# A change to a kernel

A Trainium2 kernel in raw Bass. Each change is traced through the code before it is run; then its result is given, and at the end why.

## The inputs

The reference program's inputs, by name, type and shape:

~~~text
x: float32 [64, 32, 256]
cond_2048: float32 [64, 256]
L0_cond_W_ih: float32 [256, 768]
L0_cond_W_hh: float32 [256, 768]
L0_cond_b_ih: float32 [768]
L0_cond_b_hh: float32 [768]
L0_attn_Wq: float32 [2048, 256]
L0_attn_Wk: float32 [2048, 256]
L0_attn_Wv: float32 [2048, 256]
L0_attn_Wo: float32 [256, 2048]
L0_attn_gq: float32 [128]
L0_attn_gk: float32 [128]
L0_cond2_b: float32 [256]
L0_ffn_w_gate: float32 [1024, 256]
L0_ffn_w_up: float32 [1024, 256]
L0_ffn_w_down: float32 [256, 1024]
L0_ffn_ln_weight: float32 [1024]
L1_cond_W_emb: float32 [256, 512]
L1_cond_b_emb: float32 [512]
L1_cond_g_norm: float32 [256]
L1_cond_W_qkv: float32 [256, 768]
L1_cond_g_q: float32 [16]
L1_cond_g_k: float32 [16]
L1_cond_W_out: float32 [256, 256]
L1_attn_gamma: float32 [256]
L1_attn_Wq: float32 [256, 2048]
L1_attn_Wkv: float32 [256, 256]
L1_attn_Wo: float32 [2048, 256]
L1_ffn_w_fc: float32 [1024, 256]
L1_ffn_w_proj: float32 [256, 1024]
~~~

## The kernel

This version passes the check below. Parts that the changes do not touch are left out, as marked.

~~~python
from contextlib import ExitStack
import numpy as np
import concourse.bass as bass
from concourse import mybir
F32 = mybir.dt.float32
BF16 = mybir.dt.bfloat16
I32 = mybir.dt.int32
ALU = mybir.AluOpType
ACT = mybir.ActivationFunctionType
AX = mybir.AxisListType
P = 128
B, T, D = 64, 32, 256
KD = D // P
H, HD = 16, 128
CD = 16
F = 1024
KF = F // P
GB = P // T
NA = 8
HALF = 2
BA = B // NA
TA = BA * T
GA = TA // P
# ... lines 24 to 51 left out
        self.sem, self.per_trip, self.n = sem, per_trip, 0
# ... lines 53 to 61 left out
def layers(nc, io, out):
    with ExitStack() as ctx:
# ... lines 64 to 76 left out
        h_all = sb("h_all", [P, KD, B, T])
# ... lines 78 to 82 left out
        w_big = sb("w_big", [P, 4, KD * H * HD])
        gru_mem = sb("gru_mem", [P, 2 * H * TA])
# ... lines 85 to 88 left out
        x1_late = w_big[:, 2, 3328:3840].rearrange("p (g n) -> p g n", g=GA)
        x2 = w_big[:, 2, 2048:2560].rearrange("p (g n) -> p g n", g=GA)
# ... lines 91 to 93 left out
        down_q = ffn_mem[:, 2 * F:3 * F].bitcast(BF16).rearrange("p (k n) -> p k n", k=KF)
        ln_row = ffn_mem[:, 3 * F:4 * F]
        fc_t = ffn_mem[:, 0:2 * F].rearrange("p (k n) -> p k n", k=KD)
        proj_t = ffn_mem[:, 2 * F:4 * F].rearrange("p (k n) -> p k n", k=KF)
# ... lines 98 to 103 left out
        def bank(b):
            return psum[:, b, :]
# ... lines 106 to 113 left out
        def carve(area, n):
            o = carve_at[0]
            carve_at[0] += n
            return area[:, o:o + n]
# ... lines 118 to 132 left out
        w5_tmp = [area.rearrange("p (j n) -> p j n", j=GROUP) for area in
# ... lines 134 to 136 left out
        late = W5_PARTS[-1][0]
        rest = work[:, 0:RC]
        rest_abs = work[:, 12800:12800 + RC]
        rest_tmp = [w_big[:, 2, u * GROUP * RC:(u + 1) * GROUP * RC].rearrange("p (j n) -> p j n", j=GROUP) for u in range(2)]
# ... lines 141 to 144 left out
        def w5_piece(q):
            return gru_mem[:, (q - late) * PC:(q - late + 1) * PC] if q >= late else w5[:, q * PC:(q + 1) * PC]
# ... lines 147 to 160 left out
        head_ss = work[:, 9216:9216 + TA]
        p_rows = work[:, 9728:10240]
        att_t = work[:, 10240:10752].rearrange("p (e i) -> p e i", i=T)
        o_t = gru_mem[:, 0:H * TA].rearrange("p (h n) -> p h n", h=H)
# ... lines 165 to 174 left out
        def hidden_bufs(area):
            return (area[:, 0:1024], area[:, 1024:2048], area[:, 2048:2560].bitcast(BF16),
                    area[:, 2560:3072].bitcast(BF16).rearrange("p (f n) -> p f n", f=KF), area[:, 3072:4096])
        hid_of = [hidden_bufs(gru_mem[:, 4096:8192]), hidden_bufs(w_big[:, 3, :])]
        y_max, y_scale, gate_a, up_a = (stats[:, 320 + 4 * j:320 + 4 * j + GA] for j in range(4))
        h_ss, h_ms, h_r, h_max, h_rc, h_f, *h_as = (stats[:, 336 + j:337 + j] for j in range(6 + GA))
        w_all = w_big[:, :, :].rearrange("p w n -> p (w n)")
# ... lines 182 to 212 left out
        xl_t = work[:, 9216:9728].rearrange("p (k n) -> p k n", k=KD)
        k_rot = work[:, 9728:10240].rearrange("p (s n) -> p s n", s=2)
        mask_bf = sb("mask_bf", [P, T], BF16)
        p1_t = work[:, 10496:11520].rearrange("p (g n) -> p g n", g=GA)
        r_att = work[:, 11520:12544].rearrange("p (g e j) -> p g e j", g=GA, j=T)
        q_cos = gru_mem[:, 0:4096].rearrange("p (h n) -> p h n", h=H)
        q_sin = gru_mem[:, 4096:8192].rearrange("p (h n) -> p h n", h=H)
        w5_back = [h_all.rearrange("p k b t -> p (k b t)")[:, n * 512:(n + 1) * 512] for n in range(7)] + [w_emb[:, 512:1024]]
        x3_buf = work[:, 12544:13056].rearrange("p (g n) -> p g n", g=GA)
# ... lines 222 to 228 stand in the diff
            (sem(n) for n in ("const_in", "gru_in", "steps_in", "emb_in", "raw_in", "w5_in", "wqk_in", "wv_in", "wo_in", "x_in",
                                      "x2_out", "v_in"))
        v_out = [sem(f"v_out{j}") for j in range(2)]
        v_sum, v_kept = tally("v_sum", 0), tally("v_kept", 0)
        const_on = tally("const_on", 0)
        raw_sum_on, raw_sum_all, prep_step = tally("raw_sum_on", 0), tally("raw_sum_all", 0), tally("prep_step", 0)
        ternary_on = tally("ternary_on", 0)
        shr_top = tally("shr_top", NG)
        shr_pre, shr_raised, shr_cut, rest_on, sq_on, w5_based, w5_on, shr_err, in_step, out_step = \
# ... lines 238 to 265 left out
        wa_in, wb_in, w_out_in, xc_in, xr_in, y_out = (sem(n) for n in ("wa_in", "wb_in", "w_out_in", "xc_in", "xr_in", "y_out"))
# ... lines 267 to 281 left out
        x3_turned, xt2_on, conv2_on, fc_sum, relu_on, h2_on, res_on, pj_sum, y_on = \
            (tally(n, k) for n, k in (
                ("x3_turned", 1), ("xt2_on", 1), ("conv2_on", 2 * T), ("fc_sum", KF), ("relu_on", KF), ("h2_on", KF),
                ("res_on", 1), ("pj_sum", 1), ("y_on", 1)))
        c_step, r_step = tally("c_step", 26), tally("r_step", 11)
        block = ctx.enter_context(nc.Block())
        def x1_of(c):
            return x1 if c % 2 else x1_late
        def hid_bufs(c):
            return hid_of[isinstance(c, int) and c == NA - 1]
        def o1_of(c):
            return o1_first if isinstance(c, int) and c == 0 else o1_t
        def rows_of(c):
            return first_rows if isinstance(c, int) and c == 0 else x_c
# ... lines 296 to 302 stand in the diff
            return 2 if isinstance(c, int) and c == 0 else 4
        def cqk_bank(c, g):
            return 3 - g if isinstance(c, int) and c == 0 else 5
        def cv_out(c, g):
            return bank(2 if isinstance(c, int) and c == 0 else 4)[:, g * D:(g + 1) * D]
        def pj_out(c, g):
            return bank(6 + g)[:, 0:D] if isinstance(c, int) and c == NA - 1 else bank(6)[:, g * D:(g + 1) * D]
        def own_squares(c):
            return isinstance(c, int) and c >= NA - 2
        def co_bank(c):
            return 2 if isinstance(c, int) and c == 0 else 6
        def cw_bank(c):
            return 5 if isinstance(c, int) and c == 0 else 7
# ... lines 316 to 323 left out
        def _(sp):
# ... lines 325 to 335 left out
            sp.dma_start(w_big[:, 2, :], io["Wv"]).then_inc(wv_in, 16)
            for j, src in enumerate(("Wq", "Wk")):
                sp.dma_start(w_big[:, j, :], io[src]).then_inc(wqk_in, 16)
            sp.dma_start(w_big[:, 3, :], io["Wo"]).then_inc(wo_in, 16)
# ... lines 340 to 345 left out
            def store_w5(n):
# ... lines 347 to 350 left out
                sp.dma_start(w5_dram[:, begin * PC:end * PC], gru_mem[:, 0:(end - begin) * PC] if begin == late else
# ... lines 352 to 355 left out
            with sp.Fori(0, 10) as pair:
                store_values(pair)
            store_w5(0)
            with sp.Fori(0, 4) as before:
# ... lines 360 to 378 left out
            def chunk(i, tail, ffn):
                if tail:
                    store_x2(i - 2)
                if ffn:
# ... lines 383 to 413 left out
            with sp.Fori(0, NA - 3) as last:
                chunk(last + 2, True, True)
            last_chunk(NA - 1)
            sp.wait_ge(x2_on.sem, GA * NA)
            sp.dma_start(out[:, GA * (NA - 1):GA * NA, :], x2).then_inc(y_out, 16)
            sp.wait_ge(y_out, 16)
            sp.dma_start(x_r, out[:, 0:GA, :]).then_inc(xr_in, 16)
# ... lines 421 to 423 left out
            def load_r(c):
                sp.wait_ge(x3_on.sem, c * GA)
                sp.dma_start(x_r, out[:, bass.ds(c * GA, GA), :]).then_inc(xr_in, 16)
            def store(c):
                sp.wait_ge(y_on.sem, c + 1)
                sp.dma_start(out[:, bass.ds(c * GA, GA), :], y_buf).then_inc(y_out, 16)
# ... lines 430 to 432 left out
            with sp.Fori(0, NA - 4) as c:
# ... lines 434 to 441 left out
            for g in range(GA):
                sp.wait_ge(y_on.sem, NA + g)
                sp.dma_start(out[:, GA * (NA - 1) + g:GA * (NA - 1) + g + 1, :], y_buf[:, g:g + 1, :]).then_inc(y_out, 16)
            sp.wait_ge(y_out, (NA + 2) * 16)
        @block.tensor
        def _(pe):
# ... lines 448 to 466 left out
            def value_tile(pair, n, parts=range(KD)):
# ... lines 468 to 472 left out
                for k in parts:
                    for j in range(2):
                        mm = pe.matmul(bank(4 + n)[j * B:(j + 1) * B, :], h_all[:, k, :, 2 * pair + j],
                                       w_big[:, 2, k * H * HD + n * 512:k * H * HD + (n + 1) * 512],
# ... lines 477 to 508 left out
            def qk_tiles(i, u, tiles):
                for n in tiles:
                    index, s, pair = (2 * i + u) * TILES + n, n % 2, n // 2
                    if not (isinstance(index, int) and index < 2):
                        pe.wait_ge(proj_kept.sem, index - 1)
                    for o in range(HP):
                        at = (u * HU + pair * HP + o) * HD
                        for k in range(KD):
                            mm = pe.matmul(bank(n % 2)[:, o * TA:(o + 1) * TA],
                                           w_big[:, s, k * H * HD + at:k * H * HD + at + HD],
# ... lines 519 to 521 left out
            def square_sums(unit, pair):
                pe.wait_ge(proj_kept.sem, unit * TILES + 2 * pair + 2)
                if pair == 0 and not (isinstance(unit, int) and unit == 0):
                    pe.wait_ge(ms_on.sem, unit)
                for s in range(2):
                    for o in range(HP):
                        r = slice((2 * s + o) * T, (2 * s + o + 1) * T)
                        mm = pe.matmul(bank(2)[r, 0:TA], picks[:, PAIRS - 1 - pair:PAIRS - 1 - pair + T],
                                       sq[:, pair % 2 * 2 + s, o * TA:(o + 1) * TA],
                                       start=(pair == 0), stop=(pair == PAIRS - 1))
                mm.then_inc(pick_sum.sem, 1)
            def turn_squares(unit):
                pe.wait_ge(ss_kept.sem, unit + 1)
                for g in range(GA):
                    mm = pe.transpose(bank(2)[:, TA + g * P:TA + (g + 1) * P], head_ss[:, g * P:(g + 1) * P], ident[:])
# ... lines 537 to 570 left out
            def down_turn(c, g):
# ... lines 572 to 576 left out
                for f in range(KF):
                    mm = pe.transpose(bank_bf(6)[:, f * P:(f + 1) * P], hid_q[:, f * P:(f + 1) * P], ident_bf[:])
                mm.then_inc(hq_turned.sem, 1)
            def down(c, g):
# ... lines 581 to 585 left out
                for f in range(KF):
                    mm = pe.matmul(bank(7)[:, 0:D], hq_t[:, f, :], down_q[:, f, :], start=(f == 0), stop=(f == KF - 1))
                mm.then_inc(down_sum.sem, 1)
            def turn_x1(c):
                pe.wait_ge(x1_on.sem, GA * c + GA)
                for k in range(KD):
                    for g in range(GA):
                        mm = pe.transpose(bank(3)[:, k * TA + g * P:k * TA + (g + 1) * P],
# ... lines 594 to 602 left out
            def turn_yq(c):
                pe.wait_ge(yq_on.sem, c + 1)
                for k in range(KD):
                    for g in range(GA):
                        mm = pe.transpose(bank_bf(7)[:, k * TA + g * P:k * TA + (g + 1) * P],
                                          yq[:, g * D + k * P:g * D + (k + 1) * P], ident_bf[:])
                mm.then_inc(yq_turned.sem, 1)
            def residual(c, groups, heads=range(H)):
                for g in groups:
                    for h in heads:
                        mm = pe.matmul(wo_out(c, g), o_t[:, h, g * P:(g + 1) * P],
                                       w_big[:, 3, h * D:(h + 1) * D], start=(h == 0), stop=(h == H - 1))
                    if heads[-1] == H - 1:
                        mm.then_inc(wo_sum.sem, 1)
            def chunk(i):
                c = i - 1
                first, tail, ffn = i == 0, i >= 2, i >= 1
# ... lines 620 to 627 left out
                if ffn:
# ... lines 629 to 635 left out
                if ffn:
# ... lines 637 to 644 left out
                if ffn:
# ... lines 646 to 669 left out
                if ffn:
# ... lines 671 to 676 left out
                if ffn:
# ... lines 678 to 752 left out
            def turn_w5(tiles):
                for n in tiles:
# ... lines 755 to 759 left out
            def cond_qk(c, g):
                if g == 0 and not (isinstance(c, int) and c < 2):
# ... lines 762 to 802 left out
            def q_heads(c, heads):
                for h in heads:
                    if h == 2:
                        pe.wait_ge(v1_on.sem, c + 1)
                    elif h == 3:
                        pe.wait_ge(kr_on.sem, c + 1)
                    elif h >= 4:
                        pe.wait_ge(q_on.sem, H * c + h - 3)
                    for k in range(KD):
                        mm = pe.matmul(bank((h + 2) % 4)[:, 0:TA], wq1[:, k, h * HD:(h + 1) * HD], xl_t[:, k, :],
                                       start=(k == 0), stop=(k == KD - 1))
                    mm.then_inc(qh_sum.sem, 1)
# ... lines 815 to 829 left out
                    if n >= 4:
                        pe.wait_ge(o1_on.sem, BA * c + n - 3)
                    rows = slice(b * T, (b + 1) * T)
                    pe.matmul(bank((2 + n) % 4), v1[rows, g, :], p1_t[rows, g, :], start=True, stop=True)\
                        .then_inc(pv1_sum.sem, 1)
            def rot_project(c, g, heads):
                pe.wait_ge(o1_on.sem, BA * c + (BA if g else GB))
                for h in heads:
                    mm = pe.matmul(bank(wo1_bank(g))[:, 0:D], o1_of(c)[:, h, g * P:(g + 1) * P], wo1[:, h, :],
# ... lines 839 to 850 stand in the diff
                for k in range(KD):
                    for g in range(GA):
                        mm = pe.transpose(dst[:, k * TA + g * P:k * TA + (g + 1) * P], src[:, g, k * P:(k + 1) * P], ident[:])
                return mm
            def turn_x3(c):
                pe.wait_ge(x3_on.sem, GA * c + GA)
                channels_first(bank(7), ffn1(c)[0]).then_inc(x3_turned.sem, 1)
            def turn_rows(c):
                pe.wait_ge(xn_on.sem, c + 1)
                if not (isinstance(c, int) and c == 0):
                    pe.wait_ge(cz_on.sem, GA * c)
                channels_first(bank(row_bank(c)), xn).then_inc(xn_turned.sem, 1)
            def pj(c, groups):
                if 0 in groups:
                    pe.wait_ge(h2_on.sem, KF * c + KF)
                for g in groups:
                    for f in range(KF):
                        mm = pe.matmul(pj_out(c, g), h2_t[:, f, g * P:(g + 1) * P], proj_t[:, f, :],
                                       start=(f == 0), stop=(f == KF - 1))
                    if isinstance(c, int) and c == NA - 1:
                        mm.then_inc(pj_sum.sem, 1)
                if GA - 1 in groups and not (isinstance(c, int) and c == NA - 1):
                    mm.then_inc(pj_sum.sem, 1)
            def chunk1(i, cond, rot, ffn, prep, late):
                ci, ni = i + 1, i - 1
                begun = isinstance(i, int) and i == 0
                e = NA - 1
# ... lines 878 to 885 stand in the diff
                    pe.wait_ge(xnt_on.sem, ci + 1)
                    cond_qk(ci, 0)
                if ffn and rot:
                    turn_x3(ni)
                if rot:
                    pe.wait_ge(xlt_on.sem, i + 1)
                    for j in range(2):
                        for k in range(KD):
                            mm = pe.matmul(bank(1)[:, j * TA:(j + 1) * TA], w_kv[:, k, j * HD:(j + 1) * HD], xl_t[:, k, :],
                                           start=(k == 0), stop=(k == KD - 1))
                    mm.then_inc(kv_sum.sem, 1)
                if begun:
# ... lines 898 to 901 left out
                if rot:
# ... lines 903 to 907 left out
                    q_heads(i, range(0, 2))
                if cond:
                    cond_v(ci)
                if begun:
                    q_heads(i, range(2, 4))
                    turn_yq(e)
                    q_heads(i, range(4, 6))
                    pe.wait_ge(yqt_on.sem, e + 1)
                    gate_up(e, 0)
                    q_heads(i, range(6, 9))
# ... lines 918 to 924 stand in the diff
                if begun:
                    gate_up(e, 2)
                    q_heads(i, range(10, 13))
                    gate_up(e, 3)
                    cond_scores(ci, 0)
                    cond_turn(ci, 1)
                    q_heads(i, range(13, H))
                    down_turn(e, 0)
                    rot_scores(i, 0)
# ... lines 934 to 940 left out
                    rot_project(i, 0, range(0, 8))
                    pe.wait_ge(x2_on.sem, NA * GA)
                else:
                    if rot:
                        q_heads(i, range(10, 15))
                    if cond:
                        cond_scores(ci, 0)
                    if rot:
                        q_heads(i, (15,))
                    if cond:
                        cond_turn(ci, 1)
                    if rot:
# ... lines 953 to 956 left out
                    if late:
                        pj(ni - 1, (0,))
                    if rot:
                        rot_outputs(i, 0)
                    if late:
                        pj(ni - 1, (1,))
                    if rot:
                        rot_outputs(i, 1)
                        rot_project(i, 0, range(0, 8))
                if cond:
                    if late:
                        pe.wait_ge(y_on.sem, ni)
                    cond_outputs(ci, 0)
                if rot:
                    rot_project(i, 0, range(8, H))
# ... lines 972 to 988 stand in the diff
                    turn_w5(range(PIECES))
# ... lines 990 to 996 stand in the diff
            pe.wait_ge(wqk_in, 16 * 2)
            pe.wait_ge(h_kept.sem, T)
            pe.wait_ge(const_on.sem, 10)
            for n in range(QK_TILES):
                qk_tiles(0, 0, (n,))
                if n % 2 == 0 and n:
                    square_sums(0, n // 2 - 1)
            for n in range(0, 2):
                value_tile(T // 2 - 1, n)
            square_sums(0, 3)
            for n in range(2, V_TILES):
                value_tile(T // 2 - 1, n)
            pe.wait_ge(v_kept.sem, V_TILES * T // 2 - 2)
            pe.wait_ge(wo_in, 16)
            for i in range(NA - 1):
                chunk(i)
            last_chunk(NA - 1)
# ... lines 1014 to 1021 stand in the diff
        @block.scalar
        def _(act):
            for dst, src in ((w_hh, "W_hh"), (taps, "condT")):
                act.dma_start(dst, io[src]).then_inc(hid_in, 16)
            for dst, src in ((h_rows[:, 0, :], "cond_rows"), (ident[:], "ident")):
                act.dma_start(dst, io[src]).then_inc(rows_in, 16)
            act.wait_ge(const_on.sem, 7)
            act.activation(stats[:, 444:445], magic_col[:], ACT.Tanh)
# ... lines 1030 to 1051 left out
            def from_top(n):
                upper = w5_tmp[n % NG][:, HALF:GROUP, :]
                act.wait_ge(shr_raised.sem, n + 1)
                act.activation(upper, upper, ACT.Relu, bias=top_col[:], scale=-1.0).then_inc(shr_top.sem, 1)
# ... lines 1056 to 1089 left out
            def keep_qk(unit, tiles):
                for n in tiles:
                    index, s, pair = unit * TILES + n, n % 2, n // 2
                    act.wait_ge(proj_sum.sem, index + 1)
                    if isinstance(unit, int) and unit == 0:
# ... lines 1095 to 1106 left out
                    if not (isinstance(unit, int) and unit == 0 and pair < 2):
# ... lines 1108 to 1115 left out
            def keep_sums(unit):
                act.wait_ge(pick_sum.sem, unit * PAIRS + PAIRS)
                act.activation(head_ss, bank(2)[:, 0:TA], ACT.Identity, bias=head_eps[:]).then_inc(ss_kept.sem, 1)
            def keep_means(unit):
                act.wait_ge(ss_turned.sem, unit + 1)
                if not (isinstance(unit, int) and unit == 0):
                    act.wait_ge(r_on.sem, unit)
                act.activation(qk_ms.rearrange("p (n h o) -> p n o h", n=2 * GA, o=HP),
                               bank(2)[:, TA:2 * TA].rearrange("p (n o x) -> p n o x", n=2 * GA, o=HP)[:, :, :, 0:PAIRS],
                               ACT.Copy).then_inc(ms_on.sem, 1)
            def spread_probs(unit):
                act.wait_ge(pt_on.sem, unit + 1)
                if isinstance(unit, int) and unit == 0:
# ... lines 1129 to 1138 left out
            def keep_outputs(unit, u, tiles):
                for n in tiles:
# ... lines 1141 to 1168 left out
            def keep_yq(c):
                act.wait_ge(yq_turned.sem, c + 1)
                act.activation(yq_t.rearrange("p k n -> p (k n)"), bank_bf(7)[:, 0:KD * TA], ACT.Copy)\
                    .then_inc(yqt_on.sem, 1)
            def chunk(i):
                c = i - 1
                first, tail, ffn = i == 0, i >= 2, i >= 1
# ... lines 1176 to 1183 left out
                elif ffn:
# ... lines 1185 to 1197 left out
                if ffn:
# ... lines 1199 to 1218 left out
                if ffn:
# ... lines 1220 to 1226 left out
                if ffn:
                    keep_yq(c)
            def last_chunk(i):
# ... lines 1230 to 1248 left out
                row_squares(0)
# ... lines 1250 to 1277 left out
                row_squares(1)
# ... lines 1279 to 1284 left out
            def keep_w5(tiles):
                for n in tiles:
                    act.wait_ge(w5_turned.sem, n + 1)
                    src = bank(n % 2).rearrange("p (j n) -> p j n", j=4)
                    if n < 4:
                        dst = fc_t[:, :, 2 * n * P:(2 * n + 2) * P].rearrange("p k (o n) -> p o k n", o=2)
# ... lines 1291 to 1295 left out
            def row_squares(c):
                act.wait_ge(xc_in, 16 * c + 16)
                for g in range(GA):
                    if not (isinstance(c, int) and c == 0 and g == 0):
                        act.wait_ge(xs_on.sem, GA * c + g)
                    act.activation(square_junk, rows_of(c)[:, g, :], ACT.Square, scale=float(D ** -0.5),
                                   accum_out=x_ms[:, g:g + 1]).then_inc(xs_on.sem, 1)
            def scale_rows(c):
                act.wait_ge(xr_on.sem, c + 1)
                if not (isinstance(c, int) and c == 0):
# ... lines 1306 to 1319 left out
            def keep_cond_turned(c, g):
                act.wait_ge(cturned.sem, GA * c + g + 1)
                act.activation(c_q_t[:, g].rearrange("p k n -> p (k n)"), bank(4)[:, 0:KD * P], ACT.Copy)
                if not (isinstance(c, int) and c == 0 and g == 0):
# ... lines 1324 to 1328 left out
            def spread_cond_probs(c, g):
                act.wait_ge(cpt_on.sem, GA * c + g + 1)
                if isinstance(c, int) and c == 0 and g == 0:
# ... lines 1332 to 1347 left out
            def keep_cond_outputs(c, g):
                act.wait_ge(cpv_sum.sem, GA * c + g + 1)
                if not (isinstance(c, int) and c == 0 and g == 0):
                    act.wait_ge(cw_sum.sem, GA * c + g)
                act.activation(c_o.rearrange("p k n -> p (k n)"), bank(co_bank(c))[:, 0:KD * P], ACT.Copy).then_inc(co_on.sem, 1)
            def rot_exps(c, g):
                act.wait_ge(z1_on.sem, GA * c + g + 1)
                act.activation(r_att[:, g], r_att[:, g], ACT.Exp).then_inc(e1_on.sem, 1)
            def keep_rot_outputs(c, g):
                if g == 0 and not (isinstance(c, int) and c == 0):
                    act.wait_ge(wo1_sum.sem, GA * c)
                for n in range(g * GB, (g + 1) * GB):
                    act.wait_ge(pv1_sum.sem, BA * c + n + 1)
                    act.activation(o1_of(c)[:, :, n * T:(n + 1) * T], bank((2 + n) % 4).rearrange("p (h i) -> p h i", h=H),
                                   ACT.Copy).then_inc(o1_on.sem, 1)
            def keep_x3(c):
                act.wait_ge(x3_turned.sem, c + 1)
                act.activation(ffn1(c)[1].rearrange("p k n -> p (k n)"), bank(7), ACT.Copy).then_inc(xt2_on.sem, 1)
            def keep_residual(c):
                act.wait_ge(y_out, 16 * c + 16)
                act.activation(y_buf.rearrange("p g n -> p (g n)"), x3_buf.rearrange("p g n -> p (g n)"),
                               ACT.Copy).then_inc(res_on.sem, 1)
            def relus(c, tiles):
                for f in tiles:
# ... lines 1372 to 1378 stand in the diff
            def chunk1(i, cond, rot, ffn, prep, late):
                ci, ni = i + 1, i - 1
                begun = isinstance(i, int) and i == 0
                e = NA - 1
                if rot:
                    act.wait_ge(xl_turned.sem, i + 1)
                    for k in range(KD):
                        ins = act.activation(xl_t[:, k, :], bank(0)[:, k * TA:(k + 1) * TA], ACT.Copy,
                                             scale=cols[:, GM0 + k:GM0 + k + 1])
                    ins.then_inc(xlt_on.sem, 1)
                if cond:
                    keep_cond_qk(ci, 0, 1)
                if ffn and rot:
                    keep_x3(ni)
                if begun:
                    keep_y(e)
                if cond:
                    keep_cond_qk(ci, 1, 2)
                if rot:
                    act.wait_ge(kv_sum.sem, 2 * i + 2)
# ... lines 1399 to 1404 stand in the diff
                    silu(e, 1)
                    hidden_squares(e, 0)
                if cond:
                    keep_cond_turned(ci, 0)
                if begun:
                    silu(e, 2)
                    silu(e, 3)
                    hidden_squares(e, 1)
                if cond:
                    keep_cond_turned(ci, 1)
                if begun:
                    keep_hidden(e, 0)
                if rot:
                    rot_exps(i, 0)
                    rot_exps(i, 1)
                if begun:
                    keep_hidden(e, 1)
                if cond:
                    cond_exps(ci, 0)
                if rot:
                    keep_rot_outputs(i, 0)
                if cond:
                    spread_cond_probs(ci, 0)
                if rot:
                    keep_rot_outputs(i, 1)
# ... lines 1430 to 1457 stand in the diff
            squares(GROUPS - 1)
            keep_qk(0, range(4, QK_TILES))
            act.wait_ge(raw_in, 16 * 3)
            sum_raw(0)
            keep_values(T // 2 - 1, 0)
            act.wait_ge(shr_err.sem, GROUPS)
            keep_sums(0)
            sum_raw(1)
            keep_values(T // 2 - 1, 1)
            sum_raw(2)
            for i in range(NA - 1):
                chunk(i)
# ... lines 1470 to 1477 stand in the diff
        @block.gpsimd
        def _(pool):
            const_on.raised_by(pool.memset(ones[:], 1.0))
            const_on.raised_by(pool.memset(minus_half[:], -0.5))
            const_on.raised_by(pool.memset(magic_col[:], MAGIC))
            const_on.raised_by(pool.memset(top_col[:], MAGIC + QMAX))
            const_on.raised_by(pool.memset(less_col[:], -float(QMAX)))
            const_on.raised_by(pool.memset(rms_eps[:], 1e-6))
            const_on.raised_by(pool.memset(head_eps[:], 1e-5))
# ... lines 1487 to 1499 left out
            for q in range(3, PIECES):
                times_scale(q - 3)
                if q >= late:
                    pool.wait_ge(hid_sum.sem, (q - late + 1) * PC // B + 1)
# ... lines 1504 to 1509 left out
            def head_rms(unit):
                pool.wait_ge(ms_on.sem, unit + 1)
                if not (isinstance(unit, int) and unit == 0):
# ... lines 1513 to 1517 left out
            def chunk(i, tail, ffn):
# ... lines 1519 to 1534 left out
                pool.wait_ge(lr_on.sem, c + 1)
                pool.tensor_tensor(l_b, l_mean, l_r, ALU.mult).then_inc(lb_on.sem, 1)
            def relu_squares(c, tiles):
                for f in (() if own_squares(c) else tiles):
                    pool.wait_ge(relu_on.sem, KF * c + f + 1)
                    pool.tensor_tensor(h2_t[:, f, :], relu[:, f % 2, :], relu[:, f % 2, :], ALU.mult).then_inc(h2_on.sem, 1)
            def chunk1(i, cond, rot, ffn, prep, late):
                if cond:
                    cond_squares(i + 1)
# ... lines 1544 to 1559 stand in the diff
            times_scale(PIECES - 1)
            chunk(0, False, False)
            chunk(1, False, True)
            pool.wait_ge(rest_set.sem, NG + 1)
            rest_done.raised_by(pool.tensor_tensor(blocks(rest), blocks(rest), per_block(rest_scale), ALU.mult))
            with pool.Fori(0, NA - 3) as last:
                chunk(last + 2, True, True)
            head_rms(UNITS - 2)
            hidden_rms(NA - 3, 0)
            hidden_rms(NA - 3, 1)
            row_rms(0)
            cond_squares(0)
            pool.wait_ge(pv_sum.sem, UNITS * PAIRS)
            pads_on.raised_by(pool.memset(c_v, 0.0))
            hidden_rms(NA - 2, 0)
            hidden_rms(NA - 2, 1)
            row_rms(1)
# ... lines 1577 to 1584 stand in the diff
        @block.vector
        def _(dve):
            def link(ins, step=prep_step, trip=0, fill=None):
                step.raised_by(ins)
                if fill is not None:
                    next(fill, None)
                dve.wait_ge(step.sem, step.at(trip, step.n))
            def conv(c, lags, x, y, in_on, halves, conv_on, bias):
                for lag in lags:
# ... lines 1594 to 1808 left out
            def soft_out(unit):
# ... lines 1810 to 1816 left out
                if not (isinstance(unit, int) and unit == 0):
# ... lines 1818 to 1864 left out
            def add_ffn(c, g):
                dve.wait_ge(down_sum.sem, GA * c + g + 1)
                if g == 0 and not (isinstance(c, int) and c == 0):
# ... lines 1868 to 1873 left out
            def chunk(i):
                c = i - 1
                first, tail, ffn = i == 0, i >= 2, i >= 1
# ... lines 1877 to 1880 left out
                def conv1(lags):
                    if ffn:
                        conv(c, lags, x_t, y_t, xt_on, 1, conv_on, cols[:, B0:B0 + KD])
# ... lines 1884 to 1900 left out
                if ffn:
# ... lines 1902 to 1921 left out
                if ffn:
                    quantise_y(c, flink)
                    ffn_step.end_trip()
            def last_chunk(i):
# ... lines 1926 to 1935 left out
                def conv1(lags):
                    conv(c, lags, x_t, y_t, xt_on, 1, conv_on, cols[:, B0:B0 + KD])
# ... lines 1938 to 1992 left out
            def conv_last(lags):
                conv(NA - 1, lags, x_t, y_t, xt_on, 1, conv_on, cols[:, B0:B0 + KD])
# ... lines 1995 to 1998 left out
            def film_rows(c, clink):
# ... lines 2000 to 2002 left out
                for j, op in ((0, ALU.mult), (1, ALU.add)):
                    for k in range(KD):
                        src = bank(row_bank(c))[:, k * TA:(k + 1) * TA] if j == 0 else xn_t[:, k, :]
# ... lines 2006 to 2024 left out
            def cond_soft_out(c, g, clink):
# ... lines 2026 to 2029 left out
                if not (isinstance(c, int) and c == 0 and g == 0):
# ... lines 2031 to 2044 left out
            def turn_k(c, rlink):
                dve.wait_ge(kv_sum.sem, 2 * c + 1)
                for j, tabs in enumerate(((cos_k, sin_k2), (sin_k, cos_k2))):
                    for s in range(2):
                        ins = dve.tensor_tensor(by_sequence((k_rot, k_tmp)[j][:, s, :]),
                                                by_sequence(bank(1)[:, j * TA:(j + 1) * TA]),
# ... lines 2051 to 2054 left out
            def turn_q(c, heads):
                for h in heads:
                    dve.wait_ge(qh_sum.sem, H * c + h + 1)
                    src = by_sequence(bank((h + 2) % 4)[:, 0:TA])
# ... lines 2059 to 2062 left out
            def rot_soft_in(c, g, rlink):
                att1 = r_att[:, g]
                dve.wait_ge(sc_sum.sem, GA * c + g + 1)
                if not (isinstance(c, int) and c == 0):
                    dve.wait_ge(p1_on.sem, GA * c - GA + g + 1)
                rlink(dve.transpose(att1.rearrange("p e j -> p (e j)"), bank(2 + g)))
                rlink(dve.tensor_reduce(r_max, att1, AX.X, ALU.max))
                dve.tensor_tensor(att1, att1, per_row(r_max, T), ALU.subtract).then_inc(z1_on.sem, 1)
            def rot_soft_out(c, g, rlink):
                att1 = r_att[:, g]
                dve.wait_ge(e1_on.sem, GA * c + g + 1)
                rlink(dve.tensor_reduce(r_sum, att1, AX.X, ALU.add))
# ... lines 2075 to 2083 stand in the diff
            def chunk1(i, cond, rot, ffn, prep, late):
                ci, ni = i + 1, i - 1
                def clink(ins):
                    link(ins, c_step, ci)
                def rlink(ins):
# ... lines 2089 to 2094 stand in the diff
                e = NA - 1
                def elink(ins):
                    link(ins, hid_step, e)
                def turn_heads(n):
                    for _ in range(2 * n):
                        next(heads, None)
                conv2(range(0, 3))
                if rot:
                    turn_k(i, rlink)
                if begun:
                    quantise_y(e, lambda ins: link(ins, ffn_step, e))
                    ffn_step.end_trip()
                if rot:
                    turn_heads(1)
                if cond:
                    cond_rms(ci, lambda ins: link(ins, c_step, ci, heads))
                    cond_norm(ci, 0, clink)
                    turn_heads(1)
                    cond_norm(ci, 1, clink)
                if begun:
                    hidden(e, 0, (0, 1))
                    weigh(e, 0)
                turn_heads(4)
                conv2(range(3, 4))
                if begun:
                    hidden(e, 1, (0,))
                    quantise_hidden(e, 0, elink)
                turn_heads(H)
                if begun:
                    hidden(e, 1, (1,))
                    weigh(e, 1)
                turn_heads(H)
                conv2(range(4, 7))
                if rot:
                    rot_soft_in(i, 0, rlink)
                    rot_soft_in(i, 1, rlink)
                    rot_soft_out(i, 0, rlink)
                if begun:
# ... lines 2133 to 2137 left out
                if rot:
# ... lines 2139 to 2141 left out
                if begun:
                    add_ffn(e, 1)
                if rot and not cond:
                    conv2(range(7, T))
                if late:
                    dve.wait_ge(res_on.sem, ni)
                    dve.wait_ge(pj_sum.sem, ni)
                    dve.tensor_tensor(y_buf.rearrange("p g n -> p (g n)"), bank(6),
                                      y_buf.rearrange("p g n -> p (g n)"), ALU.add).then_inc(y_on.sem, 1)
                if cond:
                    cond_soft_in(ci, 1, clink)
                if cond:
                    conv2(range(7, 10))
# ... lines 2155 to 2166 stand in the diff
                if ffn and not cond:
                    dve.wait_ge(y_out, 16 * ni + 16)
                    if rot:
                        dve.wait_ge(pj_sum.sem, ni + 1)
                        dve.tensor_tensor(y_buf.rearrange("p g n -> p (g n)"), bank(6),
                                          ffn1(ni)[0].rearrange("p g n -> p (g n)"), ALU.add).then_inc(y_on.sem, 1)
                    else:
                        for g in range(GA):
# ... lines 2175 to 2184 stand in the diff
                piece_out(PIECES - 2, part)
            errors(GROUPS - 2)
            errors(GROUPS - 1)
            for part in range(5):
                piece_out(PIECES - 1, part)
            rest_group(0)
            rest_group(1)
            for i in range(NA - 1):
                chunk(i)
# ... lines 2194 to 2201 stand in the diff
def trig_tables():
    inv = (1.0 / np.float32(10000.0) ** (np.arange(0, HD, 2, dtype=np.float32) / np.float32(HD))).astype(np.float32)
    angle = np.concatenate([inv, inv])[:, None] * np.arange(T, dtype=np.float32)[None, :]
    cos, sin = np.cos(angle).astype(np.float32), np.sin(angle).astype(np.float32)
    sign = np.where(np.arange(HD) < HD // 2, -1.0, 1.0).astype(np.float32)[:, None]
    scale = np.float32(HD ** -0.5)
    mask = np.where(np.arange(T)[None, :] > (np.arange(P) % T)[:, None], np.float32(NEG), np.float32(0))
    return np.ascontiguousarray(np.stack(
        [mask, cos, sin, cos * scale, sin * sign * scale, -cos * sign * scale, sin * scale], 1).astype(np.float32))
def host_layouts(inp):
    a = {k: np.asarray(v) for k, v in inp.items()}
    x, cond = a["x"], a["cond_2048"]
# ... lines 2214 to 2271 left out
~~~

## The check

Each version is built for the chip and then run in the instruction-level simulator with its race detector on. The run must end, and the outputs must be finite and agree with the reference within bounds. A version can fail by a data race, a semaphore race, a deadlock, NaN or inf, wrong values, a read of memory that it has not written, or a refusal by the build. The simulator fills memory that was never written with NaN and refuses most reads of bytes that still belong to an earlier tile.

## Change 1, to the kernel above

~~~diff
--- before.py
+++ after.py
@@ -222,7 +222,7 @@
         h2_t = h_all[:, 0].rearrange("p b t -> p (b t)").rearrange("p (f n) -> p f n", f=KF)
         states = h_all[:, 1].rearrange("p b t -> p (b t)")
         x3_t = states[:, 0:512].rearrange("p (k n) -> p k n", k=KD)
-        y3_t = states[:, 512:1024].rearrange("p (k n) -> p k n", k=KD)
+        y3_homes = [area.rearrange("p (k n) -> p k n", k=KD) for area in (states[:, 512:1024], w_big[:, 2, 2048:2560])]
         relu = states[:, 1024:1536].rearrange("p (u n) -> p u n", u=2)
         k_tmp = states[:, 1536:2048].rearrange("p (s n) -> p s n", s=2)
         const_in, gru_in, steps_in, emb_in, raw_in, w5_in, wqk_in, wv_in, wo_in, x_in, x2_out, v_in = \
@@ -296,7 +296,9 @@
         def ffn1(c):
             if isinstance(c, int) and c == NA - 1:
                 return x_c, *(work[:, j * 512:(j + 1) * 512].rearrange("p (k n) -> p k n", k=KD) for j in range(2))
-            return x3_buf, x3_t, y3_t
+            return x3_buf, x3_t, y3_homes[c % 2]
+        def fc_out(c, f):
+            return bank(f % 2)[:, 0:TA] if c >= NA - 2 else bank(6 + f % 2)[:, 0:TA]
         def wo_out(c, g):
             return bank(g)[:, 0:D] if isinstance(c, int) and c == NA - 1 else bank(3)[:, g * D:(g + 1) * D]
         def row_bank(c):
@@ -839,12 +841,16 @@
                                    start=(h == 0), stop=(h == H - 1), skip_group_check=True)
                 if heads[-1] == H - 1:
                     mm.then_inc(wo1_sum.sem, 1)
-            def fc(c):
-                for f in range(KF):
+            def fc(c, tiles=range(KF)):
+                if 0 in tiles:
+                    pe.wait_ge(conv2_on.sem, 2 * T * c + 2 * T)
+                    if c < NA - 2:
+                        pe.wait_ge(xt2_on.sem, c + 2)
+                for f in tiles:
                     if f >= 2:
                         pe.wait_ge(relu_on.sem, KF * c + f - 1)
                     for k in range(KD):
-                        mm = pe.matmul(bank(f % 2)[:, 0:TA], fc_t[:, k, f * P:(f + 1) * P], ffn1(c)[2][:, k, :],
+                        mm = pe.matmul(fc_out(c, f), fc_t[:, k, f * P:(f + 1) * P], ffn1(c)[2][:, k, :],
                                        start=(k == 0), stop=(k == KD - 1))
                     mm.then_inc(fc_sum.sem, 1)
             def channels_first(dst, src):
@@ -878,8 +884,6 @@
                 if isinstance(i, int) and i == 1:
                     pe.wait_ge(w5_kept.sem, PIECES)
                 if rot:
-                    if late:
-                        pe.wait_ge(relu_on.sem, KF * ni)
                     pe.wait_ge(xl_on.sem, i + 1)
                     channels_first(bank(0), xl).then_inc(xl_turned.sem, 1)
                 if cond:
@@ -918,7 +922,10 @@
                     gate_up(e, 1)
                     q_heads(i, range(9, 10))
                 elif rot:
-                    q_heads(i, range(2, 10))
+                    for h in range(2, 10, 2):
+                        q_heads(i, range(h, h + 2))
+                        if late:
+                            fc(ni - 1, range(h - 2, h))
                 if cond:
                     pe.wait_ge(cqkv_kept.sem, 3 * ci + 3)
                     cond_turn(ci, 0)
@@ -972,17 +979,18 @@
                 if cond:
                     cond_project(ci, 0)
                     if rot:
-                        rot_project(i, 1, range(0, 5))
+                        rot_project(i, 1, range(0, 5 if begun else 3))
                     cond_outputs(ci, 1)
                     if rot:
-                        rot_project(i, 1, range(5, 10))
+                        rot_project(i, 1, range(5, 10) if begun else range(3, 6))
                     cond_project(ci, 1)
+                    if rot and not begun:
+                        rot_project(i, 1, range(6, 12))
                 elif rot:
                     rot_project(i, 1, range(H))
                 if rot and not cond:
                     turn_x3(i)
-                if ffn:
-                    pe.wait_ge(conv2_on.sem, 2 * T * ni + 2 * T)
+                if ffn and ni >= NA - 2:
                     fc(ni)
                 if begun:
                     pe.wait_ge(w5_again, 16 * PIECES)
@@ -990,7 +998,7 @@
                 if prep:
                     turn_rows(i + 2)
                 if rot and cond:
-                    rot_project(i, 1, range(10, H))
+                    rot_project(i, 1, range(10 if begun else 12, H))
                 if ffn and not cond:
                     pe.wait_ge(y_on.sem, ni)
                     pj(ni, range(GA))
@@ -1014,8 +1022,8 @@
             pe.wait_ge(wb_in, 16 * 2)
             chunk1(0, True, True, False, True, False)
             chunk1(1, True, True, True, True, False)
-            with pe.Fori(0, NA - 4) as last:
-                chunk1(last + 2, True, True, True, True, True)
+            for i in range(2, NA - 2):
+                chunk1(i, True, True, True, True, True)
             chunk1(NA - 2, True, True, True, False, True)
             chunk1(NA - 1, False, True, True, False, True)
             chunk1(NA, False, False, True, False, False)
@@ -1372,7 +1380,7 @@
                     act.wait_ge(fc_sum.sem, KF * c + f + 1)
                     if f >= 2:
                         act.wait_ge(h2_on.sem, KF * c + f - 1)
-                    act.activation(relu[:, f % 2, :], bank(f % 2)[:, 0:TA], ACT.Relu).then_inc(relu_on.sem, 1)
+                    act.activation(relu[:, f % 2, :], fc_out(c, f), ACT.Relu).then_inc(relu_on.sem, 1)
                     if own_squares(c):
                         act.wait_ge(relu_on.sem, KF * c + f + 1)
                         act.activation(h2_t[:, f, :], relu[:, f % 2, :], ACT.Square).then_inc(h2_on.sem, 1)
@@ -1399,6 +1407,8 @@
                     act.activation(v1[:].rearrange("p g n -> p (g n)"), bank(0)[:, 0:GA * HD], ACT.Copy).then_inc(v1_on.sem, 1)
                 if cond:
                     keep_cond_v(ci)
+                if late:
+                    relus(ni - 1, range(KF))
                 if begun:
                     keep_yq(e)
                     silu(e, 0)
@@ -1430,28 +1440,25 @@
                 if cond:
                     cond_exps(ci, 1)
                     keep_cond_outputs(ci, 0)
+                    if prep and not begun:
+                        row_squares(i + 2)
                     spread_cond_probs(ci, 1)
                     keep_cond_outputs(ci, 1)
+                if ffn and cond:
+                    keep_residual(ni)
                 if rot and not cond:
                     keep_x3(i)
-                if ffn:
-                    relus(ni, range(0, 2))
-                if prep:
+                if ffn and ni >= NA - 2:
+                    relus(ni, range(KF))
+                if begun:
                     row_squares(i + 2)
-                if begun:
                     keep_w5(range(0, 4))
-                if ffn:
-                    relus(ni, range(2, 4))
                 if prep:
                     scale_rows(i + 2)
                 if begun:
                     keep_w5(range(4, PIECES))
-                if ffn:
-                    relus(ni, range(4, KF))
                 if cond:
                     apply_norm(ci)
-                if ffn and cond:
-                    keep_residual(ni)
             keep_qk(0, range(0, 2))
             squares(GROUPS - 2)
             keep_qk(0, range(2, 4))
@@ -1470,8 +1477,8 @@
             last_chunk(NA - 1)
             chunk1(0, True, True, False, True, False)
             chunk1(1, True, True, True, True, False)
-            with act.Fori(0, NA - 4) as last:
-                chunk1(last + 2, True, True, True, True, True)
+            for i in range(2, NA - 2):
+                chunk1(i, True, True, True, True, True)
             chunk1(NA - 2, True, True, True, False, True)
             chunk1(NA - 1, False, True, True, False, True)
             chunk1(NA, False, False, True, False, False)
@@ -1544,16 +1551,12 @@
                 if isinstance(i, int) and i == 0:
                     hidden_rms(NA - 1, 0)
                     hidden_rms(NA - 1, 1)
-                if ffn:
-                    relu_squares(i - 1, range(0, 2))
+                if late:
+                    relu_squares(i - 2, range(KF))
                 if prep:
                     row_rms(i + 2)
-                if ffn:
-                    relu_squares(i - 1, range(2, 4))
                 if cond:
                     norm_rms(i + 1)
-                if ffn:
-                    relu_squares(i - 1, range(4, KF))
             pool.wait_ge(rest_on.sem, GROUPS)
             pool.wait_ge(h_on.sem, T)
             pool.memset(probs_t[:], 0.0).then_inc(pads_on.sem, 1)
@@ -1577,8 +1580,8 @@
             norm_rms(0)
             chunk1(0, True, True, False, True, False)
             chunk1(1, True, True, True, True, False)
-            with pool.Fori(0, NA - 4) as last:
-                chunk1(last + 2, True, True, True, True, True)
+            for i in range(2, NA - 2):
+                chunk1(i, True, True, True, True, True)
             chunk1(NA - 2, True, True, True, False, True)
             chunk1(NA - 1, False, True, True, False, True)
             chunk1(NA, False, False, True, False, False)
@@ -2075,9 +2078,10 @@
                 rlink(dve.reciprocal(r_sum, r_sum))
                 rlink(dve.tensor_tensor(att1, att1, per_row(r_sum, T), ALU.mult))
                 dve.transpose(p1_t[:, g, :], att1.rearrange("p e j -> p (e j)")).then_inc(p1_on.sem, 1)
-            def add_attention1(c):
-                dve.wait_ge(xr_in, 16 * c + 16)
-                for g in range(GA):
+            def add_attention1(c, groups=range(GA)):
+                if 0 in groups:
+                    dve.wait_ge(xr_in, 16 * c + 16)
+                for g in groups:
                     dve.wait_ge(wo1_sum.sem, GA * c + g + 1)
                     dve.tensor_tensor(ffn1(c)[0][:, g, :], bank(wo1_bank(g))[:, 0:D], x_r[:, g, :], ALU.add)\
                         .then_inc(x3_on.sem, 1)
@@ -2089,6 +2093,10 @@
                     link(ins, r_step, i)
                 def conv2(lags):
                     if ffn and rot:
+                        if 0 in lags and ni == 1:
+                            dve.wait_ge(y_out, 16)
+                        if 0 in lags and ni >= 2:
+                            dve.wait_ge(fc_sum.sem, KF * (ni - 1))
                         conv(ni, lags, *ffn1(ni)[1:], xt2_on, 1, conv2_on, None)
                 heads = turn_q(i, range(H)) if rot else iter(())
                 begun = isinstance(i, int) and i == 0
@@ -2155,12 +2163,22 @@
                 if cond:
                     cond_soft_out(ci, 1, clink)
                 if cond:
-                    conv2(range(10, T))
+                    conv2(range(10, 20))
                 if cond:
                     layer_norm(ci, clink)
                     c_step.end_trip()
+                if rot and cond:
+                    if ffn:
+                        dve.wait_ge(res_on.sem, ni + 1)
+                    add_attention1(i, (0,))
+                if cond:
+                    conv2(range(20, 26))
+                if rot and cond:
+                    add_attention1(i, (1,))
                 if prep:
                     film_rows(i + 2, lambda ins: link(ins, c_step, i + 2))
+                if cond:
+                    conv2(range(26, T))
                 if rot and not cond:
                     add_attention1(i)
                     conv(i, range(T), *ffn1(i)[1:], xt2_on, 1, conv2_on, None)
@@ -2175,10 +2193,6 @@
                             dve.wait_ge(pj_sum.sem, ni + g + 1)
                             dve.tensor_tensor(y_buf[:, g, :], pj_out(ni, g), ffn1(ni)[0][:, g, :],
                                               ALU.add).then_inc(y_on.sem, 1)
-                if rot and cond:
-                    if ffn:
-                        dve.wait_ge(res_on.sem, ni + 1)
-                    add_attention1(i)
                 if rot:
                     r_step.end_trip()
             for part in range(2, 5):
@@ -2194,8 +2208,8 @@
             last_chunk(NA - 1)
             chunk1(0, True, True, False, True, False)
             chunk1(1, True, True, True, True, False)
-            with dve.Fori(0, NA - 4) as last:
-                chunk1(last + 2, True, True, True, True, True)
+            for i in range(2, NA - 2):
+                chunk1(i, True, True, True, True, True)
             chunk1(NA - 2, True, True, True, False, True)
             chunk1(NA - 1, False, True, True, False, True)
             chunk1(NA, False, False, True, False, False)
~~~

### Trace

1. Diff in order.
- `y3_t` becomes `y3_homes`: `states[:, 512:1024]` for even c, `w_big[:, 2, 2048:2560]` for odd c. The second one is the bytes of `x2`.
- `ffn1` picks by `c % 2`. `fc_out` uses banks 6/7 for c < 6 and banks 0/1 for c = 6, 7.
- `fc` takes tiles and waits `conv2_on`, plus `xt2_on` c+2 for c < 6.
- PE: the `relu_on` wait before `channels_first(bank(0), xl)` goes. `fc(ni - 1)` is interleaved with heads 2..9 when `late`. `rot_project` splits move. `fc(ni)` stays only for ni >= 6, and its `conv2_on` wait moves into `fc`.
- ACT: `relus(ni - 1)` follows `keep_cond_v`. `row_squares` and `keep_residual` move earlier.
- Pool: `relu_squares(i - 2, range(KF))` runs when `late`.
- DVE: `add_attention1` is split by group. `conv2` is split 10..19, 20..25, 26..31, with the attention adds and `film_rows` between. New waits on `y_out` and `fc_sum` come before lag 0.
- Four `Fori` loops become Python loops over i = 2..5.

2. Is each fc, relu, square and projection issued once? `late` holds for i = 2..7, giving `fc(0)`..`fc(5)`. i = 7 adds `fc(6)` and i = 8 adds `fc(7)`. ACT has the same split. Pool squares c = 0..5, and `own_squares` handles 6 and 7. `pj` covers 0..5 under `late`, then 6 and 7. Counts agree: `relu_on` ends at 64.

3. Does `c % 2` meet a symbolic c? The PE, ACT, Pool and DVE loops now pass ints. SP keeps its loop, but its printed `load_r` and `store` never call `ffn1`. No problem here.

4. Can the odd home overwrite x2 while it is being stored? SP sends `x2` with `.then_inc(y_out, 16)`. DVE at ni = 1 does `dve.wait_ge(y_out, 16)` before lag 0. SP itself waits for 16 before more work, and `store(0)` needs `y_on` 1, raised only in chunk 2, so the 16 comes from that DMA alone. The wait closes it. Any other phase-2 tenants of that slice would be in omitted lines.

5. Can `conv2(ni)` overwrite a y3 home still read by fc? At ni = 2 the home is the even one, last read by `fc(0)` in PE chunk 2. DVE in chunk 3 waits `fc_sum` 8*(2-1) = 8, all of `fc(0)`. At ni = 6 it waits 40, covering `fc(4)`. Closed by the `fc_sum` wait. ni = 7 uses `work`.

6. Banks 6/7 for fc. In chunk 2, `turn_x3(1)` writes bank 7 and `keep_x3(1)` reads it. `fc(0)` waits `xt2_on` 2, exactly that read. For f >= 2 it waits `relu_on` f-1, the read of the same bank. `pj(0)` writes bank 6 after `h2_on` 8, which follows all relus. `cond_outputs` waits `y_on` before reusing bank 6. These reuses are ordered.

7. Removed `relu_on` wait before bank 0. For c < 6 the relus no longer read banks 0/1. `fc(6)` is in chunk 7 after `rot_project`, whose `o1_on` waits free banks 0/1. `fc(7)` tiles 0 and 1 come after `pj(6)`, which waited `h2_on` 56, past every relu of c = 6. The removal is harmless for banks.

8. Can the new interleaving deadlock? In chunk 2, `fc(0)` needs `conv2_on` 64, raised at the end of DVE chunk 1, and `xt2_on` 2, raised by ACT before `relus(0)`. ACT reaches `relus` after `keep_cond_v`, and PE issues `cond_v` before the fc tiles. Pool squares follow `cond_squares`. DVE `add_attention1(i, (1,))` needs PE's last `rot_project`, which sits behind `turn_rows`, fed by ACT `scale_rows`; ACT needs nothing there from a later DVE instruction. `res_on` ni+1 comes from `keep_residual(ni)`, which needs only the store of ni-1. No cycle in the printed lines.

9. The removed PE `conv2_on` wait and x3_t. `x3_t` is a single buffer, `states[:, 0:512]`, for every c < 7. `keep_x3(c)` writes it after only `act.wait_ge(x3_turned.sem, c + 1)`, and `turn_x3(c)` waits only `x3_on` GA*c+GA. What keeps `keep_x3(ni + 1)` behind the last conv read of x3 for ni? Formerly two things did: `add_attention1(i)` followed all lags on DVE, and PE passed `conv2_on` 2T*ni+2T in chunk i before `turn_x3`. Both are gone.

10. Run it at i = 1, ni = 0. DVE order is now: lags 20..25, `add_attention1(1, (1,))` raising `x3_on` to 4, `film_rows(3)`, then `conv2(range(26, T))`, twelve increments of `conv2_on` from 52 to 64, with `x3_t` passed as the conv input. PE in chunk 2 waits `xl_on` 3 (apply_norm side) and `xnt_on` 4 (fed by `film_rows(3)`, before those lags), then `turn_x3(1)` waits `x3_on` 4. ACT then runs `keep_x3(1)`, writing all of `x3_t`. The first new wait for `conv2_on` 64 is in `fc(0)`, which comes after `turn_x3(1)`, kv and heads 0..3.

11. Could something else close this? DVE's next work after lag 31 is chunk 2's `conv2(range(0, 3))` and `turn_k`, and the latter needs `kv_sum`, issued after `turn_x3(1)`. So no printed result from after lag 31 is needed by PE or ACT before `keep_x3(1)`. `keep_residual(0)` waits `y_out`, unrelated. `cond_qk` has an unseen wait for c >= 2; it was unchanged and had no need of conv counts, since fc supplied that order. The body of `conv` is omitted, but `x` is its input for each lag. The separate engines have separate instruction streams ordered only by semaphores, so the ACT write and DVE reads are unordered. The same exposure repeats at i = 2..6.

12. Remaining moves. `add_attention1` writes `x3_buf` after `res_on` ni+1, so `keep_residual` has read it. `row_squares` writes `square_junk`, whose home is omitted. `relu` slots are guarded by `h2_on` f-1, and across chunks by `pj` before the next `fc`. Nothing further.

13. Weighing: the allocation, counts and new bank uses hold. The fault is the write-after-read on `x3_t` between ACT `keep_x3(ni + 1)` and DVE conv lags 26..31 of ni, first met in chunk 2. A race detector is expected to report it before any wrong value is compared. The residual doubt is a hidden wait in `cond_qk` or a neighbouring omitted helper.

Verdict before the run: it fails with a data race (chance of passing: 15 in 100).

### Result

The version failed with a data race.

~~~text
RaceCondition: Single-core race (core 0)
WRITE(h_all) without proper synchronization with prior op READ(h_all) which is DVE instruction #1873, but this WRITE is only synchronized with DVE instructions through #1872.
Prior Instruction I-13634 : DVE TensorScalarPtr wait:S[conv2_on]>=51 out=[dt.float32@h_all_set+2586:[[4096, 128], [32, 8], [1, 6]]] in=[dt.float32@h_all_set+2048:[[4096, 128], [32, 8], [1, 6]], dt.float32@taps_set+37:[[128, 128], [1, 1]], dt.float32@h_all_set+2586:[[4096, 128], [32, 8], [1, 6]]] op0=AluOpType.mult reverse0=False op1=AluOpType.add reverse1=False apply_transpose=False is_tensor_scalar_addr=False is_scalar_tensor_tensor=True is_tensor_tensor_scan=False negate_second_output=False  update:S[conv2_on]++1
Current Instruction I-8944 : ACT Activation wait:S[x3_turned]>=2 out=[dt.float32@h_all_set+2048:[[4096, 128], [1, 512]]] in=[dt.float32@psum_set+3584:[[4096, 128], [1, 512]], 0, 1, 0] func=ActivationFunctionType.Copy  update:S[xt2_on]++1
Prior Instruction Traceback:
  File
~~~

## Trying a fix

Steps 9 and 10 found it: `x3_turned` >= 2 marks `keep_x3(1)` writing `x3_t` at 2048; DVE #1873, writing 2586 = 2560 + 26 after `conv2_on` >= 51, is lag 26, k = 0, of `ni` = 0. The traceback is cut.

~~~diff
--- before.py
+++ after.py
@@ -1371,4 +1371,6 @@
             def keep_x3(c):
                 act.wait_ge(x3_turned.sem, c + 1)
+                if c:
+                    act.wait_ge(conv2_on.sem, 2 * T * c)
                 act.activation(ffn1(c)[1].rearrange("p k n -> p (k n)"), bank(7), ACT.Copy).then_inc(xt2_on.sem, 1)
             def keep_residual(c):
~~~

ACT now overwrites `x3_t` only after all 2 * T * c increments of the earlier chunks, so every reading lag has ended. Those lags need nothing from ACT past this wait, and lags of chunk c follow `xt2_on`, so neither a deadlock nor a miscounted wait appears. One wait serves c = 1 to 7. The doubt is a second fault in left-out homes, such as the tenants of the odd `y3_homes` slice or `square_junk`. Chance of passing: 77 in 100.

The patched version passed the check.

The run confirms that `act.wait_ge(conv2_on.sem, 2 * T * c)` removes the race and that neither a deadlock nor a second fault stops the check; the patched version was not run on a chip. It cures the fault. It gives up the overlap of `keep_x3(c)`, and of later ACT work, with the previous conv's last lags. At c = 7 it protects nothing in `x3_t`: `ffn1(7)` uses `work`. That the lags of chunk c follow `xt2_on` rests on the body of `conv`, which is left out.

## Why change 1 failed

The rule that decides the case is in the Trainium skill's architecture page: engines are ordered only by semaphores, and unsynchronised access to the same memory is a real hazard. Before the change these lines were protected twice: `add_attention1(i)` came after every lag on DVE, and PE waited for the full conv count before `fc(ni)`, ahead of the next `turn_x3`. A chip could overwrite conv input before it is read; not run.

The trace in hindsight. The verdict was right, and steps 9 and 10 decided it: the single buffer, both lost protections and the window hold when recounted. The repeat at i = 2..6 also follows from the code.

Steps 9 to 11 relied on omitted bodies: `conv`, and the unseen wait in `cond_qk`. The failing run settles that conv reads `x3_t` and that no hidden wait orders those reads before `keep_x3(1)`. Step 8's absence of a cycle was drawn from printed lines only, and the race stopped the first run before it could confirm that; the patched version, with one wait more, ran to the end.

To carry over. When a change moves reads of a single buffer behind a signal such as `x3_on`, or moves or drops a wait, check that the next writer of that buffer is still ordered after the last of those reads, for example by a wait for their count.
